# A change to a kernel

A Trainium2 kernel in raw Bass. Each change is traced through the code before it is run; then its result is given, and at the end why.

## The inputs

The reference program's inputs, by name, type and shape:

~~~text
x: float32 [8, 256, 1024]
itok_B_0_2: int32 [8]
itok_B_0_23: int32 [8]
L0_cond_W: float32 [1024, 1024]
L0_cond_lora_A: float32 [5, 1024, 32]
L0_cond_lora_B_w: float32 [1024, 32]
L1_cond_W: float32 [1024, 1024]
L1_cond_b: float32 [1024]
L1_cond_lora_As: float32 [32, 1024, 16]
L1_cond_lora_Bs: float32 [32, 16, 1024]
~~~

## The kernel

This version passes the check below. Parts that the changes do not touch are left out, as marked.

~~~python
from contextlib import ExitStack
import concourse.bass as bass
from concourse import mybir
ACT = mybir.ActivationFunctionType
ALU = mybir.AluOpType
BF16 = mybir.dt.bfloat16
F32 = mybir.dt.float32
F32R = mybir.dt.float32r
B, T, D, RA, RB, NL, NS = 8, 256, 1024, 32, 16, 5, 32
S0, S1 = 0.5, 2.0
K = D // 128
H = K // 2
U = RA + RB
NWARM = 7
class Order:
    def __init__(self, names):
        self.names = list(names)
        self.at = {n: i + 1 for i, n in enumerate(self.names)}
        assert len(self.at) == len(self.names)
PIECES = [(0, 256), (256, 512)]
def loads():
    out = []
    for k in range(H):
        out += [("B21", k, 0)] + [("A12", k, p) for p in range(2 if k == 0 else 1)]
    for k in range(H):
        out += [("B11", k, 0), ("A11", k, 0)]
    out.append(("B0", 0, 0))
    for k in range(H):
        out += [(q, k, 0) for q in ("A21", "A22", "B12", "B22")]
    return out
def lora_kernel(nc, xT, w0, w1T, la, lb, las, lbs, bias, i0, i1, out):
    def batch_steps(b):
        if b == 0:
            return ["P1", "P5", "P6", "P2a", "P7", "P2", "P3", "D", "R", "P4", "U"]
        if b + 1 < B:
            return ["P1", "P5", "P6", "P2", "P7", "D", "U", "R", "P3", "P4"]
        return ["P1", "P5", "P6", "P2a", "P7", "P2", "D", "R", "P3", "P4"]
    pe_names = (
        [("m2", i) for i in range(H)] + [("m1", i) for i in range(H)] + [("GT", 0), ("T",), ("BP", 0)]
        + [("m6", i) for i in range(H)] + [("TT",)] + [(p, i) for p in ("m5", "m7") for i in range(H)] + [("GTa",), ("BP", 1), ("GT", 1)]
        + [("TB", g, c) for c in range(2) for g in range(2)] + [("m3", 0), ("TR", 0), ("TR", 1)]
        + [("m3", i) for i in range(1, H)] + [("m4", i) for i in range(H)] + [("U", 0)]
    )
    for b in range(B):
        pe_names += [(n, b + 1) if n == "U" else (n, b) for n in batch_steps(b) if n != "P2a"]
    pe_at = Order(pe_names).at
    one = lambda q, ks=range(H): [(q, k, k + 1) for k in ks]
    two = lambda q, ks=(0, 2): [(q, k, k + 2) for k in ks]
    h = lambda l: [("H",) + t for t in l]
    l_ = lambda l: [("L",) + t for t in l]
    act_prog, dve_prog = [("TAB",)], [("WM",)]
    act_prog += h([("B21", 0, 1)]) + [("HP", 1)]
    dve_prog += [("HP", 0)] + l_([("B21", 0, 1)]) + [("LP", 0), ("LP", 1)]
    for k in range(1, H):
        act_prog += h([("B21", k, k + 1), ("A12", k, k + 1)])
        if k == H - 1:
            dve_prog += [("I", "B11", 0), ("I", "A11", 0)]
        dve_prog += l_([("B21", k, k + 1), ("A12", k, k + 1)])
    for k in range(H):
        act_prog += h([("B11", k, k + 1), ("A11", k, k + 1)])
        if k + 1 < H:
            dve_prog += [("I", "B11", k + 1), ("I", "A11", k + 1)]
        dve_prog += l_([("B11", k, k + 1), ("A11", k, k + 1)])
    act_prog += [("WH",), ("MZ", 0), ("MZ", 1), ("MZ", 2), ("MZ", 3), ("A1H",), ("WN",)]
    dve_prog += [("WL",)]
    for k in range(H):
        act_prog += h([("S2", k, k + 1), ("T2", k, k + 1)])
        dve_prog += [("I", "A22", k), ("I", "B22", k)] if k < 2 else []
        dve_prog += [("S3", k), ("T1", k), ("S2", k), ("T2", k)]
        if k == 0:
            dve_prog += [("A1L",)]
        dve_prog += [("S4", k), ("T4", k)] + l_([("S2", k, k + 1), ("T2", k, k + 1)])
        if k == 1:
            dve_prog += [("M11", i) for i in range(H)]
            act_prog += [("GTS", 0), ("T0",), ("BC",), ("BT", 0)]
    for k in range(H):
        act_prog += h([("T1", k, k + 1), ("S1", k, k + 1)])
        dve_prog += l_([("T1", k, k + 1), ("S1", k, k + 1)])
    dve_prog += [("T3", k) for k in range(H)] + [("A1D",), ("WS",)]
    for k in range(H):
        act_prog += h([("S3", k, k + 1)]) + ([("T1",)] if k == 0 else []) + h([("T3", k, k + 1)])
        dve_prog += l_([("S3", k, k + 1), ("T3", k, k + 1)])
        if k in (0, 1):
            act_prog += [("U2s", 2 * k), ("U2s", 2 * k + 1)]
    act_prog += h(two("A22")) + [("A1DH",), ("WSH",), ("P5s", 0), ("P5s", 1)] + h([("B22", 0, 2)])
    act_prog += [("P5s", 2), ("P5s", 3)] + h([("B22", 2, 4)])
    dve_prog += l_(two("A22")) + [("A1DL",), ("WSL",)] + l_(two("B22"))
    dve_prog += [("BR", 0), ("TT",), ("TU",), ("TM",)]
    act_prog += h(two("M11")) + [("TMH",), ("B1H",)] + h(two("S4") + two("T4")) + [("BQ", 0, q) for q in (1, 2, 3)]
    dve_prog += l_(two("M11")) + [("TML",), ("B1L",)] + [("M22", i) for i in range(H)] + l_(two("S4") + two("T4"))
    act_prog += h([("M22", 0, 2)]) + [("BT", 1)] + h([("M22", 2, 4)]) + [("GTS", 1)] + [("BQ", 1, q) for q in (1, 2, 3)]
    dve_prog += l_([("M22", 0, 2)]) + [("BR", 1)] + l_([("M22", 2, 4)]) + [("RG", g, c) for c in range(2) for g in range(2)]
    act_prog += [("xH", 0, 0)] + [("GR", j) for j in range(2)] + [("BH",), ("xH", 0, 1), ("aH", 0), ("gH", 0), ("RH", 0)]
    act_prog += [("RC", 0, g) for g in range(4)]
    dve_prog += [("xL", 0, 0), ("M12", 0), ("xL", 0, 1), ("SA", 0, 1), ("aL", 0), ("SA", 0, 3), ("gL", 0), ("BL",)]
    for i in range(H):
        dve_prog += ([("M12", i)] if i > 0 else []) + ([("SA", 0, 2)] if i == 0 else [("SA", 0, 4)] if i == 1 else l_([("V1", i - 2, i - 1)]))
        dve_prog += [("V1", i), ("V3", i)] + ([("RL", 0)] if i == 1 else [])
        act_prog += h([("V1", i, i + 1)])
        act_prog += h([("M21", 0, 1)] if i == 1 else [("M21", 1, 2), ("M21", 2, 3)] if i == 2 else [])
    act_prog += [("SH", 0, 1)] + h([("V3", 0, 2)]) + [("SH", 0, 2)] + h(two("V2")) + h([("V3", 2, 4)])
    dve_prog += l_([("V1", 2, 3)]) + [("SL", 0, 1)] + l_([("V1", 3, 4), ("V3", 0, 2)]) + [("SL", 0, 2)] + l_(two("V2"))
    act_prog += [("SH", 0, 3), ("SH", 0, 4), ("E1", 0)] + h([("M21", 3, 4)]) + [("UH", 0), ("E2", 0)]
    dve_prog += l_([("V3", 2, 4)]) + [("SL", 0, 3), ("SL", 0, 4)] + l_(one("M21")) + [("V4", i) for i in range(H)]
    dve_prog += [("UT", 0), ("UX", 0), ("U2", 0), ("UL", 0)] + l_([("V4", 0, 2)])
    act_prog += h(two("V4")) + [("xH", 1, 0), ("E3", 0), ("aH", 1), ("gH", 1), ("xH", 1, 1)]
    dve_prog += [("C22a", 0)] + [("UC", 0, g) for g in range(4)] + l_([("V4", 2, 4)]) + [("xL", 1, 0), ("xL", 1, 1)]
    dve_prog += [("aL", 1), ("gL", 1), ("C11", 0), ("C22b", 0), ("C12", 0)]
    act_prog += [("SH", 1, n) for n in range(1, 5)] + [("E4", 0), ("UH", 1), ("E1", 1), ("RH", 1)]
    dve_prog += [("SL", 1, n) for n in range(1, 5)] + [("UT", 1), ("UX", 1), ("U2", 1), ("UL", 1), ("RL", 1)]
    dve_prog += [("UC", 1, g) for g in range(4)]
    for b in range(1, B):
        more = b + 1 < B
        act_prog += [("E1", b)] if b > 1 else []
        act_prog += [("RC", b, g) for g in range(4)]
        if more:
            act_prog += [("aH", b + 1), ("gH", b + 1)]
            act_prog += [("E2", b), ("xH", b + 1, 0)] if b == 1 else [("xH", b + 1, 0), ("E2", b)]
            act_prog.append(("xH", b + 1, 1))
            dve_prog += [("aL", b + 1), ("gL", b + 1), ("xL", b + 1, 0), ("xL", b + 1, 1)]
        else:
            act_prog.append(("E2", b))
        act_prog.append(("E3", b))
        dve_prog.append(("C22a", b))
        if more:
            act_prog += [("UH", b + 1)] + [("SH", b + 1, n) for n in range(1, 5)]
            dve_prog += [("UT", b + 1), ("UX", b + 1), ("U2", b + 1), ("UL", b + 1)]
        dve_prog += [("C11", b), ("C22b", b)]
        if more:
            dve_prog += [("SL", b + 1, n) for n in range(1, 4)]
        act_prog.append(("E4", b))
        dve_prog.append(("C12", b))
        if more:
            act_prog.append(("RH", b + 1))
            dve_prog += [("SL", b + 1, 4), ("RL", b + 1)] + [("UC", b + 1, g) for g in range(4)]
    act_at, dve_at = Order(act_prog).at, Order(dve_prog).at
    H_at = {(n[1], k): v for n, v in act_at.items() if n[0] == "H" for k in range(n[2], n[3])}
    L_at = {(n[1], k): v for n, v in dve_at.items() if n[0] == "L" for k in range(n[2], n[3])}
    H_at["A12", 0], L_at["A12", 0] = act_at["HP", 1], dve_at["LP", 1]
    XBANK, ZBANK, YBANK, DBANK, UBANK = (5, 1), 6, 7, 0, 4
    ctx = ExitStack()
    with ctx:
        sem = lambda n: ctx.enter_context(nc.semaphore(n))
        base = -(-nc.sbuf_base // 64) * 64
        arena = ctx.enter_context(nc.sbuf_tensor("arena", [128, (nc.sbuf_usable_end - base) // 4 - 16], F32))
        def at(name, shape, dt, offset):
            return nc.alloc_sbuf_tensor_at(name, [128] + shape, dt, offset=base + offset)
        oR = {q: 8192 * n for n, q in enumerate(("A11", "B12", "A21", "A22", "B11", "B22", "A12", "B21"))}
        raw = {q: at("r" + q, [H, 512], F32, o) for q, o in oR.items()}
        oS = {s: 65536 + 16384 * n for n, s in enumerate("abcdef")}
        slots = {s: at("s" + s, [2, H, 512], F32R, o) for s, o in oS.items()}
        low = {s: at("low" + s, [H, 512], F32, oS[s] + 8192) for s in "ef"}
        oQ = 65536 + 6 * 16384
        assert base + oQ + 48952 <= nc.sbuf_usable_end - 64
        MM11 = at("MM11", [2, H, 512], F32R, oR["A11"])
        MM21 = at("MM21", [2, H, 512], F32R, oR["A12"])
        SH = at("SH", [4, 2, H, 128], F32R, oS["e"])
        zo = [at(f"zo{n}", [512], F32, oR["A21"] + 2048 * i) for i, n in enumerate(("11", "12", "22", "21"))]
        Rg = at("Rg", [2, D], F32, oR["B11"])
        G = at("G", [K, B * RB], F32, oR["B22"])
        R = at("R", [D], F32R, oR["B22"] + 4096)
# ... lines 162 to 175 left out
        THL = at("THL", [2, B, RA], F32R, oQ + 44032)
# ... lines 177 to 191 left out
        STA = [at(f"STA{i}", [T], F32R, oQ + 36864 + 1536 * i) for i in range(2)]
        STC = [at(f"STC{i}", [128], F32R, oQ + 37888 + 1536 * i) for i in range(2)]
        RC = at("RC", [512], F32R, oQ + 39936)
# ... lines 195 to 197 left out
        HOME = {"A12": "b", "B21": "d", "A11": "a", "B11": "c", "S2": "e", "T2": "f", "S3": "a", "T3": "f", "S1": "c",
                "A22": "d", "B22": "e", "T1": "b", "S4": "a", "T4": "b", "M22": "c", "V1": "f", "V2": "b", "V3": "a",
                "V4": "d"}
        FROM = {"S3": "A11", "T3": "B12", "S1": "A21", "T1": "B11", "S4": "A12", "T4": "B21", "M22": "A22", "V3": "A21",
                "V4": "A22"}
        def home(q):
            return {"M11": MM11, "M21": MM21}[q] if q in ("M11", "M21") else slots[HOME[q]]
        def source(q, lo, hi):
            if q in ("S2", "V1"):
                return low["e" if q == "S2" else "f"][:, lo:hi, :]
            if q == "T2":
                return low["f"][:, lo:hi, :]
            if q in ("M11", "V2"):
                return M11[:, lo:hi, :]
            if q == "M21":
                return bank[lo][:, :].unsqueeze(1)
            return raw[FROM.get(q, q)][:, lo:hi, :]
        bank = [ctx.enter_context(nc.psum_tensor(f"bank{i}", [128, 512], F32)) for i in range(8)]
        s_pe, s_act, s_dve = sem("s_pe"), sem("s_act"), sem("s_dve")
# ... lines 217 to 228 left out
        def x_quarters():
            return (xraw[:, k:k + H, c:c + 128] for c in (0, 128) for k in (0, H))
        block = ctx.enter_context(nc.Block())
        @block.gpsimd
        def _(eng):
# ... lines 234 to 259 left out
            def add(name, k, o, i):
                eng.dma_start(o, i, accum_op=ALU.add).then_inc(d_sum[name, k], 16)
# ... lines 262 to 273 left out
            def load_v(b):
                if b >= 1:
                    eng.wait_ge(s_dve, dve_at["RL", b - 1])
                    eng.wait_ge(s_act, act_at["RC", b - 1, 3])
                for o in (96, 112):
                    eng.dma_start(Rraw[o:o + RB, :], lbs[bass.ds(ia1[b], 1), :, :].rearrange(
                        "o r n -> (o r) n")).then_inc(d_Rv, 16)
            tt = eng.tensor_tensor
            for k in range(H):
                eng.wait_ge(s_act, max(act_at["U2s", k], act_at["P5s", k]))
                add("U2P5", k, raw["A21"][:, k, :], raw["A22"][:, k, :])
            xa1, xa2, xb1, xb2 = x_quarters()
            for op in pool_prog[10:]:
                if op == "slot":
                    eng.wait_ge(s_pe, pe_at["BP", 1])
                    ins = eng.memset(slot[:, :, :].bitcast(F32), 0.0)
                elif op == "RC":
# ... lines 291 to 296 left out
                elif op == "v0":
                    load_v(0)
                    for k in range(H):
                        eng.wait_ge(s_dve, max(dve_at["V3", k], L_at["M11", k]))
                        add("V2", k, M11[:, k, :], raw["A21"][:, k, :])
                    continue
                else:
# ... lines 304 to 306 left out
                    if n == 1:
                        eng.wait_ge(s_dve, dve_at["xL", b, 1])
                        ins = tt(xb2, xb1, xb2, ALU.add)
                    elif n == 3:
# ... lines 311 to 319 left out
        def xhl(b, half, p, k, c):
            return (X1 if half == 0 else X2[b % 2])[:, p, k, c]
        def s_raw(n):
            k, c = {1: (H, 128), 2: (0, 0), 3: (0, 128), 4: (H, 0)}[n]
            return xraw[:, k:k + H, c:c + 128]
        @block.sync
        def _(eng):
            def load(q, k, p):
                if q == "B0":
                    o, i = rawB0[:, :, :], lb
                else:
                    r, c = H * (q in ("A12", "A22", "B21", "B22")), 512 * (q in ("A21", "A22", "B12", "B22"))
                    lo, hi = PIECES[p] if (q, k) == ("A12", 0) else (0, 512)
                    o = raw[q][:, k, lo:hi]
                    i = (w0 if q[0] == "A" else w1T)[128 * (r + k):128 * (r + k + 1), c + lo:c + hi]
                eng.dma_start(o, i).then_inc(d_w[q, k, p], 16)
# ... lines 336 to 339 left out
            def load_a0(b):
                if b >= 1:
                    eng.wait_ge(s_dve, dve_at["aL", b - 1])
                else:
                    eng.wait_ge(s_dve, dve_at["BR", 1])
                eng.dma_start(rawA0[:, :, :], la[bass.ds(ia0[b], 1), :, :, :].rearrange(
                    "o p k r -> p (o k) r")).then_inc(d_a0, 16)
            def load_x(b):
                if b >= 1:
                    eng.wait_ge(s_dve, dve_at["SL", b - 1, 4])
                else:
                    eng.wait_ge(s_pe, pe_at["GTa",])
                eng.dma_start(xraw[:, :, :], xT[b]).then_inc(d_x, 16)
            def load_r(b):
                g, q = divmod(b, 4)
                if b >= 1:
                    eng.wait_ge(s_dve, dve_at["RL", b - 1])
                else:
                    eng.wait_ge(s_dve, dve_at["RG", 1, 1])
                for o in (0, 32, 64):
                    eng.dma_start(Rraw[o:o + 32, :], Rg[32 * q:32 * q + 32, g, :]).then_inc(d_R, 16)
            def store(b, i, j, z):
                c = slice(512 * j, 512 * (j + 1))
                eng.dma_start(out[T * b + 128 * i:T * b + 128 * (i + 1), c], zo[z][:, :]).then_inc(d_z[z], 16)
# ... lines 364 to 381 left out
            for b in range(B):
                if b + 1 < B:
                    load_r(b + 1)
                eng.wait_ge(s_dve, dve_at["C11", b])
                store(b, 0, 0, 0)
                if b + 2 < B:
                    load_a0(b + 2)
                eng.wait_ge(s_dve, dve_at["C22b", b])
                store(b, 1, 1, 2)
                eng.wait_ge(s_dve, dve_at["C12", b])
                store(b, 0, 1, 1)
                if b + 2 < B:
                    load_x(b + 2)
                eng.wait_ge(s_act, act_at["E4", b])
                store(b, 1, 0, 3)
            for i in range(4):
                eng.wait_ge(d_z[i], 16 * B)
        @block.scalar
        def _(eng):
            def copy(o, i, scale=1.0):
                return eng.activation(o, i, ACT.Copy, scale=scale)
            def wait_raw(q, lo, hi):
# ... lines 404 to 418 left out
                elif q == "M21":
                    eng.wait_ge(s_pe, pe_at["m4", lo])
            def wait_home(q, lo, hi):
                last = {"S3": ("GT", 0), "T1": ("GT", 0), "S1": ("BP", 0), "A22": ("BP", 0), "B22": ("m6", H - 1),
                        "T3": ("m6", H - 1), "S4": ("m7", H - 1), "T4": ("m5", H - 1), "M22": ("GTa",),
                        "V1": ("BP", 1), "V2": ("m4", H - 1), "V3": ("m3", H - 1), "V4": ("m4", H - 1)}
                if q in last:
                    eng.wait_ge(s_pe, pe_at[last[q]])
                elif q == "M11":
                    eng.wait_ge(s_dve, max(L_at["S3", k] for k in range(lo, hi)))
                elif q == "M21":
                    eng.wait_ge(s_dve, max(L_at["S4", k] for k in range(lo, hi)))
                    eng.wait_ge(d_bb, 128)
            for op in act_prog:
# ... lines 433 to 465 left out
                elif k == "MZ":
                    eng.wait_ge(s_pe, pe_at["m2", op[1]])
                    ins = copy(M11[:, op[1], :], bank[H + op[1]][:, :])
                elif k == "U2s":
                    eng.wait_ge(s_pe, pe_at["m6", op[1]])
                    eng.wait_ge(s_dve, L_at["S1", op[1]])
                    ins = copy(raw["A21"][:, op[1], :], bank[op[1]][:, :])
                elif k == "P5s":
                    eng.wait_ge(s_pe, pe_at["m5", op[1]])
                    eng.wait_ge(s_dve, L_at["A22", op[1]])
                    ins = copy(raw["A22"][:, op[1], :], bank[H + op[1]][:, :])
                elif k == "T0":
                    eng.wait_ge(s_pe, pe_at["T",])
                    eng.wait_ge(s_pool, pool_at["tz"])
                    ins = copy(t0[0:2 * RA, :], bank[6][0:2 * RA, 0:256])
                elif k == "T1":
                    eng.wait_ge(s_pe, pe_at["TT",])
                    ins = copy(t1[:, :, :].rearrange("p y n -> p (y n)"), bank[6][:, 0:256])
                elif k == "TMH":
                    eng.wait_ge(s_dve, dve_at["TM",])
                    ins = copy(THL[:, 0, :, :], Tm[:, :, :])
                elif k == "GTS":
                    c = op[1]
                    eng.wait_ge(s_pe, pe_at["GT", c])
                    ins = copy(gts[:, 512 * c:512 * (c + 1)], bank[(4, 7)[c]][:, :])
                elif k == "BC":
                    eng.wait_ge(s_pe, pe_at["BP", 0])
                    ins = copy(Bh[0:32, :], bank[5][0:32, :], S0)
                elif k == "BT":
                    c = op[1]
                    eng.wait_ge(s_pe, pe_at["BP", c])
                    if c == 1:
                        eng.wait_ge(s_dve, dve_at["BR", 0])
# ... lines 499 to 504 left out
                elif k == "GR":
                    j = op[1]
                    eng.wait_ge(s_pe, pe_at["TR", j])
                    eng.wait_ge(s_dve, L_at["B22", H - 1])
                    ins = copy(G[:, 4 * j:4 * j + 4, :].rearrange("p k n -> p (k n)"), bank[6 + j][:, :], S1)
# ... lines 510 to 512 left out
                    ins = copy(bhl[0:1, 0, :], braw[0:1, :])
                elif k == "RC":
                    _, b, g = op
                    eng.wait_ge(d_Rv, 32 * (b + 1))
                    if b >= 1:
                        eng.wait_ge(s_pe, pe_at["R", b - 1])
                    else:
                        eng.wait_ge(s_pool, pool_at["RC"])
                    ins = copy(RC[32 * g:32 * g + RB, :], Rraw[96:96 + RB, 512 * (g % 2):512 * (g % 2 + 1)])
                elif k == "RH":
                    b = op[1]
                    eng.wait_ge(d_R, 48 * (b + 1))
                    eng.wait_ge(d_Rv, 32 * (b + 1))
                    if b >= 1:
                        eng.wait_ge(s_pe, pe_at["P4", b - 1])
                    else:
                        eng.wait_ge(d_one, 128)
                    ins = copy(R[:, :], Rraw[:, :])
                elif k == "xH":
                    _, b, h = op
                    eng.wait_ge(d_x, 16 * (b + 1))
                    if b == 0:
                        eng.wait_ge(s_pe, pe_at[("TR", 1) if h else ("TB", 1, 1)])
                    elif h == 0:
                        eng.wait_ge(s_pe, pe_at["P1", b - 1])
                    elif b == 1:
                        eng.wait_ge(s_dve, dve_at["V4", H - 1])
                    else:
                        eng.wait_ge(s_pe, pe_at["P4", b - 2])
                    ins = copy(xhl(b, h, 0, slice(0, H), slice(0, T)), xraw[:, H * h:H * (h + 1), :])
                elif k == "aH":
                    b = op[1]
                    eng.wait_ge(d_a0, 16 * (b + 1))
                    if b == 0:
                        eng.wait_ge(s_pool, pool_at["slot"])
                    else:
                        eng.wait_ge(s_pe, pe_at["U", b - 1])
                    ins = copy(slot[:, :, 0:RA], rawA0[:, :, :])
                elif k == "gH":
                    b = op[1]
                    if b == 0:
                        eng.wait_ge(s_act, act_at["GR", 1])
                    ins = copy(slot[:, :, 96:128].rearrange("p k (d r) -> p k d r", d=2),
                               G[:, :, RB * b:RB * (b + 1)].unsqueeze(2).to_broadcast([128, K, 2, RB]))
                elif k == "SH":
                    _, b, n = op
                    if b == 0:
                        eng.wait_ge(s_dve, dve_at["SA", 0, n])
                        eng.wait_ge(s_pe, pe_at["m3", H - 1])
                    else:
                        eng.wait_ge(s_pool, pool_at["SA", b, n])
                        eng.wait_ge(s_pe, pe_at[{1: "P5", 2: "P6", 3: "P7", 4: "P3"}[n], b - 1])
                    ins = copy(SH[:, n - 1, 0, :, :], s_raw(n))
                elif k == "UH":
                    b = op[1]
                    eng.wait_ge(s_pe, pe_at["U", b])
                    if b >= 2:
                        eng.wait_ge(s_pe, pe_at["P4", b - 2])
                    ins = copy(STA[b % 2][:, :], bank[UBANK][:, 0:T])
                elif k in ("E1", "E2", "E3", "E4"):
                    b = op[1]
                    z = int(k[1]) - 1
                    eng.wait_ge(s_pe, pe_at[("P1", "P6", "P7", "P4")[z], b])
                    if b >= 1:
                        eng.wait_ge(d_z[z], 16 * b)
# ... lines 578 to 582 left out
        def _(eng):
            def rest(o, i, h):
                return eng.tensor_tensor(o, i, h.bitcast(F32), ALU.subtract)
            for op in dve_prog:
                k = op[0]
# ... lines 588 to 626 left out
                elif k == "S4":
                    i = op[1]
                    eng.wait_ge(s_dve, max(dve_at["S2", i], L_at["A12", i]))
                    ins = eng.tensor_tensor(raw["A12"][:, i, :], raw["A12"][:, i, :], low["e"][:, i, :], ALU.subtract)
                elif k == "T1":
# ... lines 632 to 635 left out
                elif k == "T2":
                    i = op[1]
                    eng.wait_ge(s_dve, max(dve_at["T1", i], dve_at["I", "B22", min(i, 1)]))
                    if i > 1:
                        eng.wait_ge(d_sum["I_B22", i], 16)
                    ins = eng.tensor_tensor(low["f"][:, i, :], raw["B22"][:, i, :], raw["B11"][:, i, :], ALU.subtract)
                elif k == "T3":
                    i = op[1]
                    eng.wait_ge(s_dve, max(dve_at["T1", i], dve_at["I", "B22", min(i, 1)]))
                    if i > 1:
                        eng.wait_ge(d_sum["I_B22", i], 16)
                    ins = eng.tensor_tensor(raw["B12"][:, i, :], raw["B22"][:, i, :], raw["B12"][:, i, :], ALU.subtract)
                elif k == "T4":
                    i = op[1]
                    eng.wait_ge(s_dve, max(dve_at["T2", i], L_at["B21", i]))
                    ins = eng.tensor_tensor(raw["B21"][:, i, :], raw["B21"][:, i, :], low["f"][:, i, :], ALU.subtract)
                elif k in ("M11", "M12", "M22"):
                    i = op[1]
                    p, bk, o = {"M11": ("m1", i, M11), "M22": ("m7", i, raw["A22"]),
                                "M12": ("m3", H + i, raw["A21"])}[k]
                    eng.wait_ge(s_pe, pe_at[p, i])
                    if k == "M11":
                        eng.wait_ge(s_act, act_at["MZ", i])
# ... lines 659 to 661 left out
                elif k == "V1":
                    i = op[1]
                    eng.wait_ge(s_pe, pe_at["BP", 1])
                    eng.wait_ge(s_dve, dve_at["M12", i])
                    ins = eng.tensor_tensor(low["f"][:, i, :], raw["A21"][:, i, :], M11[:, i, :], ALU.subtract)
# ... lines 667 to 670 left out
                elif k == "V4":
                    i = op[1]
                    eng.wait_ge(d_sum["V2", i], 16)
                    eng.wait_ge(s_dve, L_at["M22", i])
                    eng.wait_ge(s_act, H_at["M21", i])
                    ins = eng.tensor_tensor(raw["A22"][:, i, :], bank[i][:, :], M11[:, i, :], ALU.subtract)
                elif k == "WL":
# ... lines 678 to 723 left out
                elif k == "RG":
                    _, g, c = op
                    eng.wait_ge(s_pe, pe_at["TB", g, c])
                    eng.wait_ge(s_act, act_at["BQ", c, 3])
                    ins = eng.tensor_tensor(Rg[:, g, 512 * c:512 * (c + 1)], bank[4 + 2 * g + c][:, :],
                                            Brep[:, 512 * c:512 * (c + 1)], ALU.add)
                elif k == "RL":
                    eng.wait_ge(s_act, act_at["RH", op[1]])
                    eng.wait_ge(s_pool, pool_at["mkc"])
                    ins = eng.scalar_tensor_tensor(out=R[64:128, :], in0=R[64:128, :].bitcast(F32), scalar=mk[64:128, 0:1],
# ... lines 734 to 737 left out
                elif k == "xL":
                    _, b, h = op
                    eng.wait_ge(s_act, act_at["xH", b, h])
                    a = slice(0, H), slice(0, T)
                    ins = rest(xhl(b, h, 1, *a), xraw[:, H * h:H * (h + 1), :], xhl(b, h, 0, *a))
                elif k == "SA":
                    n = op[2]
                    xa1, xa2, xb1, xb2 = x_quarters()
                    eng.wait_ge(s_dve, dve_at[{1: ("xL", 0, 1), 3: ("SA", 0, 1), 2: ("SA", 0, 3), 4: ("SA", 0, 2)}[n]])
                    o, i0_, i1_, f = {1: (xb2, xb1, xb2, ALU.add), 3: (xb1, xa1, xb1, ALU.subtract),
                                      2: (xa1, xb2, xa1, ALU.subtract), 4: (xa2, xa2, xa1, ALU.subtract)}[n]
                    ins = eng.tensor_tensor(o, i0_, i1_, f)
                elif k == "SL":
                    _, b, n = op
                    eng.wait_ge(s_act, act_at["SH", b, n])
                    ins = rest(SH[:, n - 1, 1, :, :], s_raw(n), SH[:, n - 1, 0, :, :])
                elif k == "aL":
                    eng.wait_ge(s_act, act_at["aH", op[1]])
                    ins = rest(slot[:, :, RA:2 * RA], rawA0[:, :, :], slot[:, :, 0:RA])
                elif k == "gL":
                    b = op[1]
                    eng.wait_ge(s_act, act_at["gH", b])
                    ins = rest(slot[:, :, 64:64 + RB], G[:, :, RB * b:RB * (b + 1)], slot[:, :, 96:96 + RB])
                elif k == "UT":
                    eng.wait_ge(s_act, act_at["UH", op[1]])
                    ins = rest(tmp[:, :], bank[UBANK][:, 0:T], STA[op[1] % 2][:, :])
                elif k == "UX":
                    eng.wait_ge(s_dve, dve_at["UT", op[1]])
                    ins = eng.tensor_tensor(tmp[:, :], bank[UBANK][:, T:2 * T], tmp[:, :], ALU.add)
                elif k == "U2":
                    b = op[1]
                    eng.wait_ge(s_dve, dve_at["UT", b])
                    ins = eng.tensor_copy(STA[b % 2][64:96, :], bank[UBANK][0:RA, 0:T])
                elif k == "UL":
                    b = op[1]
                    eng.wait_ge(s_dve, dve_at["UX", b])
                    ins = eng.tensor_tensor(STA[b % 2][32:64, :], bank[UBANK][32:64, 0:T], tmp[0:RA, :], ALU.add)
                elif k == "UC":
                    _, b, g = op
                    eng.wait_ge(s_dve, dve_at["UX", b])
                    if b < 2:
                        eng.wait_ge(d_one, 128)
# ... lines 780 to 782 left out
                elif k in ("C11", "C22a", "C22b", "C12"):
                    b = op[1]
                    z, bk, n = {"C11": (0, ZBANK, "R"), "C22a": (2, YBANK, "P5"), "C22b": (2, DBANK, "R"),
                                "C12": (1, YBANK, "P3" if b else "R")}[k]
                    eng.wait_ge(s_pe, pe_at[n, b])
                    if k == "C22b":
                        eng.wait_ge(s_dve, dve_at["C22a", b])
                    else:
                        eng.wait_ge(s_act, act_at[("E1", "E2", "E3")[z], b])
                    ins = eng.tensor_tensor(zo[z][:, :], bank[bk][:, :], zo[z][:, :], ALU.add)
                ins.then_inc(s_dve, 1)
        @block.tensor
        def _(eng):
            mm = eng.matmul
            signals = []
            def done(ins, *name):
                signals.append(name)
                ins.then_inc(s_pe, 1)
            eng.wait_ge(s_dve, dve_at["WM",])
            for _ in range(NWARM):
                mm(bank[3][:, :], warm[:, 0:128], warm[:, :], start=True, stop=True)
            wflat = Wall[:, :, :].rearrange("p k r -> p (k r)")
            def up_pass(m, half, q, last):
                for y in range(2):
                    lo = 96 * (8 * half + m) + RA * (1 - y)
                    n = 2 * RA if last else 3 * RA
                    ins = mm(bank[5][0:n, :], wflat[:, lo:lo + n], q[:, y, m % H, :], start=(m == 0 and y == 0),
                             stop=(m == K - 1 and y == 1), skip_group_check=True)
                return ins
            cols = lambda i: slice(128 * i, 128 * (i + 1))
            PASSES = ((0, 0), (0, 1), (1, 0))
# ... lines 814 to 841 left out
            def by_columns(name, first, a, b, banks, start):
                sa, sb = home(a), home(b)
                for i in range(H):
                    first(i)
                    for n, (x, y) in enumerate(PASSES):
                        for k in range(H):
                            if i == 0 and n == 0:
                                eng.wait_ge(s_act, max(H_at[a, k], H_at[b, k]))
                            elif i == 0 and n == 1:
                                eng.wait_ge(s_dve, L_at[b, k])
# ... lines 852 to 884 left out
            def second_gt(halves):
                for m0 in halves:
                    for n, (x, y) in enumerate(PASSES):
                        for m in range(m0, m0 + H):
                            w, q = (A1[:, x, m, :], slots["c"]) if m < H else (A1d[:, x, m - H, :], slots["d"])
                            ins = mm(bank[7][:, :], w, q[:, y, m % H, :], start=(n == 0 and m == 0),
                                     stop=(n == 2 and m == K - 1), skip_group_check=True)
                return ins
            eng.wait_ge(s_act, act_at["P5s", 3])
            eng.wait_ge(s_dve, L_at["S1", H - 1])
            done(second_gt([0]), "GTa")
            eng.wait_ge(s_dve, max(dve_at["WSL",], L_at["B22", H - 1]))
            eng.wait_ge(s_act, act_at["P5s", 1])
            eng.wait_ge(s_act, act_at["WN",])
# ... lines 899 to 901 left out
            eng.wait_ge(s_act, act_at["A1DH",])
            eng.wait_ge(s_dve, max(dve_at["A1DL",], L_at["A22", H - 1]))
            done(second_gt([H]), "GT", 1)
            eng.wait_ge(s_dve, max(dve_at["TML",], dve_at["B1L",]))
            for c in range(2):
                if c == 0:
                    eng.wait_ge(s_act, max(act_at["P5s", 0], act_at["P5s", 2]))
                else:
                    eng.wait_ge(s_dve, dve_at["BR", 1])
# ... lines 911 to 918 left out
            def transposes():
                eng.wait_ge(s_act, act_at["GTS", 1])
                for j in range(2):
                    eng.wait_ge(s_dve, dve_at["RG", 1, j])
                    for n in range(4):
                        i = 4 * j + n
                        ins = eng.transpose(bank[6 + j][:, 128 * n:128 * (n + 1)], gts[:, 128 * i:128 * (i + 1)], ident[:, :])
                    done(ins, "TR", j)
            def third(i):
                if i == 1:
                    transposes()
                eng.wait_ge(s_dve, dve_at["RG", *divmod(i, 2)])
                if i >= 2:
                    eng.wait_ge(s_act, act_at["GR", i - 2])
            by_columns("m3", third, "S4", "B22", H, True)
            by_columns("m4", lambda i: eng.wait_ge(s_dve, dve_at["M22", i]), "A22", "T4", 0, False)
            TA, TB_ = slice(0, 128), slice(128, 256)
            def low_rank(b):
                eng.wait_ge(s_dve, dve_at["xL", b, 1])
                eng.wait_ge(s_dve, dve_at["gL", b])
                if b == 0:
                    eng.wait_ge(s_dve, dve_at["M12", UBANK - H])
                else:
                    eng.wait_ge(s_dve, dve_at["UC", b - 1, 3])
                for k in range(K):
                    x = (X1 if k < H else X2[b % 2])[:, :, k % H, :]
                    ins = mm(bank[UBANK][:, :], slot[:, k, :], x, start=(k == 0), stop=(k == K - 1))
                done(ins, "U", b)
            def product(bk, x, m, start, lead=None, stop=True, passes=range(3)):
                for n in passes:
                    px, pm = ((1, 0), (0, 1), (0, 0))[n]
                    for k in range(H):
                        if lead is not None:
                            lead(n, k)
                        ins = mm(bk[:, :], x(px, k), m(pm, k), start=(start and n == 0 and k == 0),
                                 stop=(stop and n == 2 and k == H - 1), skip_group_check=True)
                return ins
            def delta(bk, b, tok, j, start=False):
                c = slice(512 * j, 512 * (j + 1))
                return mm(bk[:, :], STA[b % 2][:, tok], R[:, c], start=start, stop=True, skip_group_check=True)
            low_rank(0)
            for b in range(B):
                bX, bZ, bY, bD = bank[XBANK[b % 2]], bank[ZBANK], bank[YBANK], bank[DBANK]
                xa1, xb1 = (lambda p, k, t=t: xhl(b, 0, p, k, t) for t in (TA, TB_))
                xa2, xb2 = (lambda p, k, t=t: xhl(b, 1, p, k, t) for t in (TA, TB_))
                s = {n: (lambda p, k, n=n: SH[:, n - 1, p, k, :]) for n in range(1, 5)}
                m_ = lambda q: (lambda p, k: home(q)[:, p, k, :])
                def made(q):
                    if b > 0:
                        return None
                    def lead(p, k):
                        if p == 0:
                            eng.wait_ge(s_act, H_at[q, k])
                        elif p == 1:
                            eng.wait_ge(s_dve, L_at[q, k])
                    return lead
                for step in batch_steps(b):
                    if step == "P1":
                        if b >= 2:
                            eng.wait_ge(s_act, act_at["E4", b - 2])
                        elif b == 0:
                            eng.wait_ge(s_dve, dve_at["M12", XBANK[0] - H])
                        else:
                            eng.wait_ge(s_dve, dve_at["V4", XBANK[1]])
                        ins = product(bX, xa1, m_("M11"), True, made("M11"))
                    elif step == "P2a":
                        eng.wait_ge(s_dve, dve_at[("C11", b - 1) if b >= 1 else ("M12", ZBANK - H)])
                        product(bZ, xa2, m_("M21"), True, made("M21"), stop=False, passes=(0,))
                        continue
                    elif step == "P2":
                        if b >= 1:
                            eng.wait_ge(s_dve, dve_at["C11", b - 1])
                        product(bZ, xa2, m_("M21"), True, made("M21"), stop=False, passes=range("P2a" in batch_steps(b), 3))
                        eng.wait_ge(s_dve, dve_at["UL", b])
                        eng.wait_ge(s_dve, dve_at["RL", b])
                        ins = delta(bZ, b, TA, 0)
                    elif step == "P6":
                        eng.wait_ge(s_act, act_at["E1", b])
                        eng.wait_ge(s_dve, dve_at["SL", b, 2])
                        ins = product(bX, s[2], m_("V2"), False, made("V2"))
                    elif step == "P5":
                        if b >= 1:
                            eng.wait_ge(s_dve, dve_at["C12", b - 1])
                        else:
                            eng.wait_ge(s_dve, dve_at["M12", YBANK - H])
                        eng.wait_ge(s_dve, dve_at["SL", b, 1])
                        ins = product(bY, s[1], m_("V1"), True, made("V1"))
                    elif step == "P7":
                        eng.wait_ge(s_act, act_at["E2", b])
                        eng.wait_ge(s_dve, dve_at["SL", b, 3])
                        ins = product(bX, s[3], m_("V3"), False, made("V3"))
                    elif step == "D":
                        if b >= 1:
                            eng.wait_ge(s_dve, dve_at["C22b", b - 1])
                        else:
                            eng.wait_ge(s_dve, dve_at["V4", DBANK])
                        ins = delta(bD, b, TB_, 1, start=True)
                    elif step == "U":
                        low_rank(b + 1)
                        continue
                    elif step == "R":
                        eng.wait_ge(s_act, max(act_at["E3", b], act_at["RC", b, 3]))
                        eng.wait_ge(s_dve, max(dve_at["C22a", b], dve_at["UC", b, 3]))
                        if b == 0:
                            eng.wait_ge(d_bb, 128)
                        for g, bk in enumerate((bZ, bY, bX, bD)):
                            r = slice(32 * g, 32 * g + 32)
                            ins = mm(bk[:, :], STC[b % 2][r, :], RC[r, :], start=False, stop=True, skip_group_check=True)
                    elif step == "P3":
                        eng.wait_ge(s_dve, dve_at["C22a", b])
                        eng.wait_ge(s_dve, dve_at["SL", b, 4])
                        product(bY, s[4], m_("M22"), False, made("M22"), stop=False)
                        ins = delta(bY, b, TA, 1)
                    elif step == "P4":
                        eng.wait_ge(s_act, act_at["E3", b])
                        product(bX, xb2, m_("V4"), False, made("V4"), stop=False)
                        ins = delta(bX, b, TB_, 0)
                    done(ins, step, b)
            assert signals == [tuple(n) for n in pe_names]
_INS = ["xT", "w0", "w1T", "la", "lb", "las", "lbs", "bias", "i0", "i1"]
def kernel(**inputs):
    import numpy as np
    import concourse.bacc as bacc
# ... lines 1042 to 1055 left out
    }
    nc = bacc.Bacc("TRN2", target_bir_lowering=False, num_devices=1)
    args = [nc.dram_tensor(n, arrays[n].shape, mybir.dt.from_np(arrays[n].dtype), kind="ExternalInput").ap()
            for n in _INS]
    out = nc.dram_tensor("out", (B * T, D), F32, kind="ExternalOutput").ap()
    lora_kernel(nc, *args, out)
    r = run_bass_kernel_spmd(nc, [arrays], core_ids=[0])
    return r.results[0]["out"].reshape(B, T, D)
~~~

## The check

Each version is built for the chip and then run in the instruction-level simulator with its race detector on. The run must end, and the outputs must be finite and agree with the reference within bounds. A version can fail by a data race, a semaphore race, a deadlock, NaN or inf, wrong values, a read of memory that it has not written, or a refusal by the build. The simulator fills memory that was never written with NaN and refuses most reads of bytes that still belong to an earlier tile.

## Change 1, to the kernel above

~~~diff
--- before.py
+++ after.py
@@ -31,18 +31,16 @@
 def lora_kernel(nc, xT, w0, w1T, la, lb, las, lbs, bias, i0, i1, out):
     def batch_steps(b):
         if b == 0:
-            return ["P1", "P5", "P6", "P2a", "P7", "P2", "P3", "D", "R", "P4", "U"]
-        if b + 1 < B:
-            return ["P1", "P5", "P6", "P2", "P7", "D", "U", "R", "P3", "P4"]
-        return ["P1", "P5", "P6", "P2a", "P7", "P2", "D", "R", "P3", "P4"]
+            return ["U", "P1", "P5", "P6", "P2a", "P7", "P2", "P3", "D", "R", "P4"]
+        return ["P1", "U", "P5", "P6", "P2a", "P7", "P2", "D", "R", "P3", "P4"]
     pe_names = (
         [("m2", i) for i in range(H)] + [("m1", i) for i in range(H)] + [("GT", 0), ("T",), ("BP", 0)]
         + [("m6", i) for i in range(H)] + [("TT",)] + [(p, i) for p in ("m5", "m7") for i in range(H)] + [("GTa",), ("BP", 1), ("GT", 1)]
         + [("TB", g, c) for c in range(2) for g in range(2)] + [("m3", 0), ("TR", 0), ("TR", 1)]
-        + [("m3", i) for i in range(1, H)] + [("m4", i) for i in range(H)] + [("U", 0)]
+        + [("m3", i) for i in range(1, H)] + [("m4", i) for i in range(H)]
     )
     for b in range(B):
-        pe_names += [(n, b + 1) if n == "U" else (n, b) for n in batch_steps(b) if n != "P2a"]
+        pe_names += [(n, b) for n in batch_steps(b) if n != "P2a"]
     pe_at = Order(pe_names).at
     one = lambda q, ks=range(H): [(q, k, k + 1) for k in ks]
     two = lambda q, ks=(0, 2): [(q, k, k + 2) for k in ks]
@@ -102,17 +100,18 @@
     dve_prog += l_([("V1", 2, 3)]) + [("SL", 0, 1)] + l_([("V1", 3, 4), ("V3", 0, 2)]) + [("SL", 0, 2)] + l_(two("V2"))
     act_prog += [("SH", 0, 3), ("SH", 0, 4), ("E1", 0)] + h([("M21", 3, 4)]) + [("UH", 0), ("E2", 0)]
     dve_prog += l_([("V3", 2, 4)]) + [("SL", 0, 3), ("SL", 0, 4)] + l_(one("M21")) + [("V4", i) for i in range(H)]
-    dve_prog += [("UT", 0), ("UX", 0), ("U2", 0), ("UL", 0)] + l_([("V4", 0, 2)])
-    act_prog += h(two("V4")) + [("xH", 1, 0), ("E3", 0), ("aH", 1), ("gH", 1), ("xH", 1, 1)]
-    dve_prog += [("C22a", 0)] + [("UC", 0, g) for g in range(4)] + l_([("V4", 2, 4)]) + [("xL", 1, 0), ("xL", 1, 1)]
+    dve_prog += [("UT", 0), ("UX", 0), ("U2", 0), ("UL", 0)]
+    act_prog += h(two("V4")) + [("E3", 0), ("xH", 1, 0), ("xH", 1, 1), ("aH", 1), ("gH", 1)]
+    dve_prog += [("C22a", 0)] + l_(two("V4")) + [("UC", 0, g) for g in range(4)] + [("xL", 1, 0), ("xL", 1, 1)]
     dve_prog += [("aL", 1), ("gL", 1), ("C11", 0), ("C22b", 0), ("C12", 0)]
-    act_prog += [("SH", 1, n) for n in range(1, 5)] + [("E4", 0), ("UH", 1), ("E1", 1), ("RH", 1)]
-    dve_prog += [("SL", 1, n) for n in range(1, 5)] + [("UT", 1), ("UX", 1), ("U2", 1), ("UL", 1), ("RL", 1)]
-    dve_prog += [("UC", 1, g) for g in range(4)]
+    act_prog += [("SH", 1, 1), ("E4", 0), ("SH", 1, 2), ("SH", 1, 3), ("E1", 1), ("UH", 1), ("SH", 1, 4), ("RH", 1)]
+    dve_prog += [("SL", 1, n) for n in range(1, 5)]
     for b in range(1, B):
         more = b + 1 < B
-        act_prog += [("E1", b)] if b > 1 else []
+        act_prog += [("E1", b), ("UH", b)] if b > 1 else []
         act_prog += [("RC", b, g) for g in range(4)]
+        dve_prog += [("UT", b), ("UX", b), ("U2", b), ("UL", b)] + ([("RL", 1)] if b == 1 else [])
+        dve_prog += [("UC", b, g) for g in range(4)]
         if more:
             act_prog += [("aH", b + 1), ("gH", b + 1)]
             act_prog += [("E2", b), ("xH", b + 1, 0)] if b == 1 else [("xH", b + 1, 0), ("E2", b)]
@@ -121,18 +120,15 @@
         else:
             act_prog.append(("E2", b))
         act_prog.append(("E3", b))
-        dve_prog.append(("C22a", b))
+        dve_prog += [("C22a", b), ("C11", b), ("C22b", b)]
         if more:
-            act_prog += [("UH", b + 1)] + [("SH", b + 1, n) for n in range(1, 5)]
-            dve_prog += [("UT", b + 1), ("UX", b + 1), ("U2", b + 1), ("UL", b + 1)]
-        dve_prog += [("C11", b), ("C22b", b)]
-        if more:
+            act_prog += [("SH", b + 1, n) for n in range(1, 5)]
             dve_prog += [("SL", b + 1, n) for n in range(1, 4)]
         act_prog.append(("E4", b))
         dve_prog.append(("C12", b))
         if more:
             act_prog.append(("RH", b + 1))
-            dve_prog += [("SL", b + 1, 4), ("RL", b + 1)] + [("UC", b + 1, g) for g in range(4)]
+            dve_prog += [("SL", b + 1, 4), ("RL", b + 1)]
     act_at, dve_at = Order(act_prog).at, Order(dve_prog).at
     H_at = {(n[1], k): v for n, v in act_at.items() if n[0] == "H" for k in range(n[2], n[3])}
     L_at = {(n[1], k): v for n, v in dve_at.items() if n[0] == "L" for k in range(n[2], n[3])}
@@ -956,7 +952,6 @@
             def delta(bk, b, tok, j, start=False):
                 c = slice(512 * j, 512 * (j + 1))
                 return mm(bk[:, :], STA[b % 2][:, tok], R[:, c], start=start, stop=True, skip_group_check=True)
-            low_rank(0)
             for b in range(B):
                 bX, bZ, bY, bD = bank[XBANK[b % 2]], bank[ZBANK], bank[YBANK], bank[DBANK]
                 xa1, xb1 = (lambda p, k, t=t: xhl(b, 0, p, k, t) for t in (TA, TB_))
@@ -988,7 +983,7 @@
                     elif step == "P2":
                         if b >= 1:
                             eng.wait_ge(s_dve, dve_at["C11", b - 1])
-                        product(bZ, xa2, m_("M21"), True, made("M21"), stop=False, passes=range("P2a" in batch_steps(b), 3))
+                        product(bZ, xa2, m_("M21"), True, made("M21"), stop=False, passes=(1, 2))
                         eng.wait_ge(s_dve, dve_at["UL", b])
                         eng.wait_ge(s_dve, dve_at["RL", b])
                         ins = delta(bZ, b, TA, 0)
@@ -1014,7 +1009,7 @@
                             eng.wait_ge(s_dve, dve_at["V4", DBANK])
                         ins = delta(bD, b, TB_, 1, start=True)
                     elif step == "U":
-                        low_rank(b + 1)
+                        low_rank(b)
                         continue
                     elif step == "R":
                         eng.wait_ge(s_act, max(act_at["E3", b], act_at["RC", b, 3]))
~~~

### Trace

1. The hunks, in order.
- `batch_steps`: "U" now comes first in batch 0 and directly after "P1" in batches 1 to 7; every batch gets "P2a". Touches the PE order, bank 4 (`UBANK`), bank 6, X1, X2, `slot`.
- `pe_names`: ("U", 0) leaves the prefix, U is numbered with its own batch. Touches all `s_pe` values.
- Programs at the seam of batches 0 and 1: ACT runs E3 0, xH 1 0, xH 1 1, aH 1, gH 1, SH 1 1, E4 0, SH 1 2, SH 1 3, E1 1, UH 1, SH 1 4, RH 1. DVE runs C22a 0, both L V4, UC 0, xL 1 0, xL 1 1. Touches X1, X2[1], SH, STA, zo.
- Loop over b: UH, UT, UX, U2, UL, UC move from b + 1 to b; C11 and C22b follow C22a directly.
- The standalone `low_rank(0)` is removed.
- P2 uses `passes=(1, 2)`.
- Step "U" calls `low_rank(b)`.

2. Does `assert signals == ...` hold? The prefix counts 4+4+3+4+1+8+3+4+3+3+4 = 41 names. Each batch adds 10, since "P2a" ends in `continue` without `done` and `low_rank` calls `done(ins, "U", b)` itself. Batch 0: U=42, P1=43, P5=44, P6=45, P7=46, P2=47, P3=48, D=49, R=50, P4=51. Batch 1: P1=52, U=53. The names and the signals agree, and every UH, UT, UC, RL name occurs once, so `Order` builds.

3. Accumulation in bank 6. P2a runs pass 0 with `start=(start and n == 0 and k == 0)`, after `dve_at["C11", b - 1]`. P2 runs n = 1, 2, so it never sets start again. All eight batches contain "P2a"; the group is opened exactly once.

4. Waits that travel with U. `low_rank(b)` holds `eng.wait_ge(s_dve, dve_at["xL", b, 1])`, `dve_at["gL", b]` and `dve_at["UC", b - 1, 3]`. Before the change, U of batch b was issued ahead of P1 of batch b, so P1 stood behind the xL wait. Now for b ≥ 1 P1 is issued ahead of these waits. P1 is `product(bX, xa1, m_("M11"), True, made("M11"))`, with `xa1` = `xhl(b, 0, p, k, TA)`, that is `X1[:, p, k, 0:128]`. Writers of X1: ACT xH b 0 (p = 0) and DVE xL b 0 (p = 1). Is P1 of batch b still behind both?

5. Batch 0. U is first, waits for xL 0 1, which follows xL 0 0 on DVE, and xL 0 0 waited on `act_at["xH", b, h]`. P1 0 is covered.

6. Batch 1. P1's own wait is `eng.wait_ge(s_dve, dve_at["V4", XBANK[1]])`, V4 1, which protects bank 1 only; `made` returns None for b > 0. The earlier PE waits of batch 0:
- P2: UL 0, RL 0. P3: C22a 0, SL 0 4. D: V4 0.
- R: `max(act_at["E3", b], act_at["RC", b, 3])` = E3 0; `max(dve_at["C22a", b], dve_at["UC", b, 3])` = UC 0 3; `d_bb`.
- P4: E3 0, then `H_at["V4", k]` and `L_at["V4", k]`.

The highest ACT position seen is E3 0; the new list reads `("E3", 0), ("xH", 1, 0)`, so xH 1 0 is one beyond. The highest DVE position seen is UC 0 3; the list continues `("xL", 1, 0), ("xL", 1, 1)`, one and two beyond. An indirect path? The printed waits of UC 0 3 are UX 0 and `d_one`; lines 780 to 782 are left out. C22a 0 waits on P5 0 and E3 0. None of the printed waits reaches xH 1 0, and no wait of UC 0 3 can cover xL 1 0, which comes after it on the same queue.

The first matmul of P1 1 has n = 0, px = 1, so it reads `X1[:, 1, 0, 0:128]`, the bytes that `rest(xhl(b, h, 1, *a), ...)` of xL 1 0 writes. In the other direction, xH 1 0 waits only on `d_x` ≥ 32 and `pe_at["P1", b - 1]` = 43, not on 52, and xL 1 0 waits only on xH 1 0. The Trainium skill, "Trainium Architecture — The Big Picture", states that the engines run in parallel and synchronize only through semaphores. The PE read and the DVE write of X1 are therefore unordered, whichever happens first in time: a data race in SBUF. The bytes hold batch 0's or batch 1's values, so they are not unwritten memory.

7. Batch 2 and batch 7. R of batch 1 waits on `dve_at["C22a", 1]`, and the loop appends `("xL", b + 1, 0), ("xL", b + 1, 1)` before `("C22a", b)`. P1 2 is thus behind xL 2 1. Likewise R 6 waits on C22a 6, after xL 7 1. Only batch 1 is exposed.

8. Overwrite of X1 while U reads it? U of batch b now reads X1 after P1 b, and the only PE count that xH b+1 0 itself waits on is `pe_at["P1", b]`. On ACT, aH b+1 precedes it with `eng.wait_ge(s_pe, pe_at["U", b - 1])`; for aH 2 that is 53, U 1. That wait closes it, and protects `slot` too. For xH 1 0, value 43 lies after U 0 = 42. X2[b % 2] is rewritten behind P4 b − 2, later than U b − 2.

9. Bank 4 and STA. U b waits on UC b−1 3, which follows UT, UX, U2, UL of b − 1; UT waited on UH, so the ACT read of bank 4 is finished as well. UH b waits on U b and, for b ≥ 2, P4 b − 2, the last `delta` that reads STA[b % 2]. P2 b waits on UL b and RL b before `delta`. Closed.

10. A cycle before the race? C22a 0 now precedes L V4 on DVE and needs P5 0 and E3 0. E3 0 needs P7 0 (46), which needs E2 0, SL 0 3 and V3, all earlier. H V4 precedes E3 0 and its `wait_raw` branch is left out. R 0 needs UC 0 3, which needs UX 0. P4 0 needs L V4, behind C22a 0. xL 1 0 needs xH 1 0, behind E3 0 and `load_x(1)`, which waits on SL 0 4. PE reaches P1 1.

11. A cycle afterwards? E1 1 needs 52 and `d_z[0]` ≥ 16, stored after C11 0. UH 1 needs 53, which needs xL 1 1, gL 1, UC 0 3. SL 1 4 needs SH 1 4, behind UH 1; UT 1 follows. P7 1 needs E2 1, behind aH 2 (`load_a0(2)` waits on aL 1). R 1 needs E3 1, behind xH 2 0 (`load_x(2)` waits on SL 1 4) and C22a 1. C11 1 and C22b 1 need R 1; SH 2 4 needs P3 1 and P4 1 needs only E3 1. The printed waits form no cycle; the order of `pool_prog` is left out.

12. Weighing. Build, numbering, accumulation flags and progress hold. One fault is certain on every schedule: P1 of batch 1 reads X1 with no semaphore path from xH 1 0 or xL 1 0, because the wait on `dve_at["xL", 1, 1]` moved behind it with U. Wrong values are possible only if PE arrives early, and would show later. The forecast is that the race detector reports a data race on X1 at the start of batch 1.

Verdict before the run: it fails with a data race (chance of passing: 4 in 100).

### Result

The version failed with a data race.

~~~text
RaceCondition: Single-core race (core 0)
READ(X1_101) without proper synchronization with prior op WRITE(X1_101) which is DVE instruction #175, but this READ is only synchronized with DVE instructions through #174.
Prior Instruction I-1794 : DVE TensorTensor wait:S[s_act]>=120 out=[dt.float32r@X1_101_set+1024:[[2048, 128], [1, 1024]]] in=[dt.float32@xraw_100_set:[[2048, 128], [1, 1024]], dt.float32@X1_101_set:[[2048, 128], [1, 1024]]] op=AluOpType.subtract  update:S[s_dve]++1
Current Instruction I-2917 :  PE Matmult wait:S[s_dve]>=160 out=[dt.float32@bank1_set:[[512, 128], [1, 512]]] in=[dt.float32r@MM11_65_set:[[4096, 128], [1, 512]], dt.float32r@X1_101_set+1024:[[2048, 128], [1, 128]]] start_tensor_calc=True stop_tensor_calc=False tile_size=(128, 128) tile_position=(0, 0) 
~~~

## Trying a fix

Step 6 found this: the write is `xL 1 0` (its `s_act>=120` is `xH 1 0`); the PE read is P1 of batch 1, `s_dve>=160` being V4 1. #174 is `UC 0 3`. P1's own branch can supply the wait; moving U back would undo the change.

~~~diff
--- before.py
+++ after.py
@@ -975,5 +975,5 @@
                             eng.wait_ge(s_dve, dve_at["M12", XBANK[0] - H])
                         else:
-                            eng.wait_ge(s_dve, dve_at["V4", XBANK[1]])
+                            eng.wait_ge(s_dve, max(dve_at["V4", XBANK[1]], dve_at["xL", b, 0]))
                         ins = product(bX, xa1, m_("M11"), True, made("M11"))
                     elif step == "P2a":
~~~

The `else` branch serves only batch 1. `xL 1 0` follows `xH 1 0`, so its count covers both halves of X1, and V4 1 lies earlier on DVE. `xL 1 0` needs E3 0, UC 0 3 and `load_x(1)`, none printed as needing P1 1, so no cycle arises. Later batches are held by R's wait on C22a. The left-out Pool order and `UC` waits remain the risk of a second, hidden fault. Chance of passing: 84 in 100.

The patched version passed the check.

The run confirms the added wait; the patched version was not run on a chip. It cures the fault, and P1 of batch 1 still precedes the `xL 1 1` and `gL 1` waits of U. The V4 term of the `max` is redundant. The message counts one higher than `dve_at`, where `UC 0 3` is 173 and `xL 1 0` is 174. No hidden fault appeared.

## Why change 1 failed

The rule that decides the case comes from the message and from the Trainium skill, "Trainium Architecture — The Big Picture": engines are ordered only through semaphores. Before the change, `low_rank(1)` ran at the end of batch 0, and its `eng.wait_ge(s_dve, dve_at["xL", b, 1])` protected P1 of batch 1. A chip is exposed too: if PE starts P1 of batch 1 before `xH 1 0` and `xL 1 0` have written X1, P1 multiplies batch 0's x, in whole or in part (not run).

The trace in hindsight. Step 6 decided it. One remark in step 1 is false: the `pe_names` hunk does not touch all `s_pe` values, since 1 to 51 name the same steps as before. Steps 6, 10 and 11 rested partly on left-out lines: the rest of UC, the V4 branch of `wait_raw`, the place where `load_x(1)` is issued, and `pool_prog`. The message confirms that PE reached P1 of batch 1. The patched version keeps the same program orders and ran to its end, so steps 10 and 11 were right that no cycle stops it. The trace named no second fault, and the run showed none.

To carry over. When a step is moved later on an engine's queue, its semaphore waits move with it: list the instructions that it no longer precedes and find, for each operand they read or write, a wait that still reaches the earlier writer, and for each that they overwrite, also the earlier readers. Check the seam of the first two trips separately, because its program order is written apart from the loop.
